# A change to a kernel

A Trainium2 kernel in raw Bass. Each change is traced through the code before it is run; then its result is given, and at the end why.

## The inputs

From the reference program:

~~~python
kernel_name = 'mk_flamingo_gated_d1_seqx_r4_e28f19'
~~~

The reference program's inputs, by name, type and shape:

~~~text
x: float32 [4, 512, 512]
itok_BxS_13_99985: int32 [4, 512]
ctx_2048: float32 [4, 512, 512]
g_xattn: float32 [1]
g_ffn: float32 [1]
L0_ffn_gate_w: float32 [512, 1536]
L0_ffn_up_w: float32 [512, 1536]
L0_ffn_down_w: float32 [1536, 512]
L0_ffn_gate_scale: float32 [1536]
L0_ffn_up_scale: float32 [1536]
L0_ffn_down_scale: float32 [512]
~~~

## The kernel

This version passes the check below. Parts that the changes do not touch are left out, as marked.

~~~python
from contextlib import ExitStack
import concourse.bass as bass
from concourse import mybir
F32, F16, BF16, I32 = mybir.dt.float32, mybir.dt.float16, mybir.dt.bfloat16, mybir.dt.int32
ALU = mybir.AluOpType
ACT = mybir.ActivationFunctionType
AX = mybir.AxisListType
RMAX = bass.bass_isa.ReduceOp.max
ds = bass.ds
P = 128
LN_EPS = 1e-5
VOCAB, EXPERTS = 25000, 4
PER_EXPERT = VOCAB // EXPERTS
X_SCALE = 2.0 ** 11
POW2_MASK = 0x7F800000
FP8_STEP = 2.0 ** 20
FP8_FLOOR = FP8_STEP * 2.0 ** -6 * (1 + 2.0 ** -19)
def build(nc, x, token_ids, ctx, g_xattn, g_ffn, gate_w, up_w, down_w, gate_scale, up_scale, down_scale, out):
    B, S, D = x.shape
    TOK = B * S
    TILES = TOK // P
    E = ctx.shape[0]
    KC = D // P
    INNER = gate_w.shape[1]
    IC = INNER // P
    STEPS = TILES + E - 1
    GROUPS = TOK // 512
    TPG = TILES // GROUPS
    SLABS = 3 * IC
    EARLY = 22
    EARLY_NORMS = 18
    MORE_GU = 26
    LAST_DOWN = 32
# ... lines 34 to 36 left out
    ROUNDS = TILES + STATS1_LEAD + STATS2_LAG
    assert E == EXPERTS and KC == 4 and D == 512 and IC == 3 * KC
    x_rows = x.rearrange("b s d -> (b s) d")
    out_rows = out.rearrange("b s d -> (b s) d")
# ... lines 41 to 45 left out
    with ExitStack() as stack:
        def sb(name, shape, dt):
            return stack.enter_context(nc.sbuf_tensor(name, shape, dt))
        def sem(name):
            return stack.enter_context(nc.semaphore(name))
# ... lines 51 to 124 left out
        us_rows = sb("us_rows", [IC, P], F32)
        gs = sb("gs", [P, IC], F32)
        us = sb("us", [P, IC], F32)
        dsc = sb("dsc", [P, D], F32)
        dsb = sb("dsb", [P, D], F32)
# ... lines 130 to 154 left out
        f_inv = sb("f_inv", [P, IC], F32)
        gate_mul = sb("gate_mul", [P, IC], F32)
        up_mul0 = sb("up_mul0", [P, IC], F32)
        up_mul = sb("up_mul", [P, IC], F32)
        bank = [stack.enter_context(nc.psum_tensor(f"bank{i}", [P, 512], F32)) for i in range(8)]
        Z, HT, XT, Y, X2T, SMALL = bank[0], bank[1], bank[2], bank[3], bank[4], bank[6]
        MT_SECOND = [bank[4], bank[3], bank[5], bank[7]]
        MT_NEXT = [bank[5], bank[7], bank[4]]
        MT_FIRST = [bank[5], bank[7], bank[0], bank[1]]
        ACC = [bank[0], bank[1], bank[2], bank[3]]
        GATE = [bank[5], bank[7]]
        UP = [bank[6], bank[4]]
        M_SUM = 192
# ... lines 168 to 185 left out
        scales_T = sem("scales_T")
        scales_done = sem("scales_done")
        tanh_done = sem("tanh_done")
        gates_done = sem("gates_done")
        ssq_done = sem("ssq_done")
        msum_done = sem("msum_done")
# ... lines 192 to 225 left out
        norm_done = sem("norm_done")
        fchain = sem("fchain")
        norms_read = sem("norms_read")
        b2_done = sem("b2_done")
        pool_f = sem("pool_f")
        binv_done = sem("binv_done")
        fscale_done = sem("fscale_done")
        gate_done = sem("gate_done")
        up_done = sem("up_done")
        sg_done = sem("sg_done")
        fuse_done = sem("fuse_done")
# ... lines 237 to 244 left out
        N_CONSTS = 14
        def slab_tile(g, t):
            v = X2[:, g, :, :, :, :] if isinstance(g, int) else X2[:, ds(g, 1), :, :, :, :]
            pat = "p a k t i -> p (a k t i)" if isinstance(g, int) else "p g a k t i -> p (g a k t i)"
            return v.rearrange(pat).bitcast(F32)[:, t * D:(t + 1) * D]
        def x2_part(tile, part):
            if isinstance(tile, int):
                return X2[:, tile // TPG, part, :, tile % TPG, :]
            return X2[:, ds(tile >> 2, 1), part, :, ds(tile & 3, 1), :].rearrange("p a k b i -> p (a k b) i")
        def x2_group(g, part, k):
            if isinstance(g, int):
                return X2[:, g, part, k, :, :].rearrange("p t i -> p (t i)")
            return X2[:, ds(g, 1), part, k, :, :].rearrange("p g t i -> p (g t i)")
        def slab_slot(n):
            return n % 2 if first_slab(6) <= n < EARLY else n % 4
        def slab_turn(n):
            return sum(slab_slot(m) == slab_slot(n) for m in range(n + 1))
        def slab_before(n):
            return max((m for m in range(n) if slab_slot(m) == slab_slot(n)), default=None)
        def gu_slab(a, k):
            return 2 * KC * a + k if 2 * KC * a + k < EARLY_NORMS else MORE_GU + k - 2
        def down_slab(c):
            return EARLY_NORMS + c if c < 2 * KC else LAST_DOWN + c - 2 * KC
        def experts(s, lo, code):
            if lo % 2 == 0:
                return code & 3, (code >> 2) & 3
            return (s - ((code >> 4) & 15)) & 3, code & 3
        def quantised(lo):
            return 0 if lo < 3 or lo >= STEPS else 1 if 6 <= lo < 12 or 14 <= lo < 18 else 2
        def first_slab(lo):
            return sum(quantised(i) for i in range(lo))
        def slot_of(n, lo, i):
            return slab_slot(n) if isinstance(n, int) else (first_slab(lo) + i) % 2
        def slabs_of(s, lo):
            return [s - lo + first_slab(lo) + i for i in range(quantised(lo))]
        def squared_of(s, lo):
            n = 2 if lo in (4, 5) else quantised(lo) if 6 <= lo < STEPS - 1 else 0
            return [s - lo + max(first_slab(lo) - 2, 0) + i for i in range(n)]
        def is_last_unit(g, c):
            return isinstance(g, int) and g == GROUPS - 1 and c == IC - 1
        def fuse_part(g, c, part):
            return last_parts[:, part, :] if is_last_unit(g, c) else (fh, fl)[part][:, c % 2, :]
        def xs_tile(tile):
            if isinstance(tile, int):
                return xs[:, tile, :]
            return xs[:, ds(tile, 1), :].rearrange("p a d -> p (a d)")
        def ln_col(r, which, i):
            if isinstance(r, int):
                return ln_tab[:, r, which, i:i + 1]
            return ln_tab[:, ds(r, 1), which, i:i + 1].rearrange("p a i -> p (a i)")
        block = stack.enter_context(nc.Block())
        @block.sync
        def _(sp):
# ... lines 298 to 305 left out
            def load_slab(n):
                if slab_before(n) is not None:
                    sp.wait_ge(sum_done, slab_before(n) + 1)
                for a in range(3):
                    for k in range(2 * KC):
                        if n == gu_slab(a, k):
                            src = (gate_v if k < KC else up_v)[:, k % KC, a * 512:(a + 1) * 512]
                for c in range(IC):
                    if n == down_slab(c):
                        src = down_v[:, c, :]
                sp.dma_start(ws[:, slab_slot(n)], src).then_inc(w_in[slab_slot(n)], 16)
# ... lines 317 to 323 left out
        def _(pool):
# ... lines 325 to 350 left out
            def gather(t, done):
                g.indirect_dma_start(out=xs[:, t, :], out_offset=None, in_=x_rows[:],
                                     in_offset=bass.IndirectOffsetOnAxis(ap=order[:, t:t + 1], axis=0)
                                     ).then_inc(done, 16)
            def ln_scalars(r, slot, lo, hi):
                rr = slice(r, r + 1) if isinstance(r, int) else ds(r, 1)
                pool.wait_ge(mv_done, r + 1)
                g.tensor_tensor(ln_tab[:, rr, lo:hi, 0], prep[:, slot:slot + 1, lo:hi, 1], ln_half[:, :, lo:hi],
                                ALU.pow).then_inc(ln_chain, 1)
                pool.wait_ge(ln_chain, r + 1)
                g.tensor_tensor(ln_tab[:, rr, lo:hi, 1], prep[:, slot:slot + 1, lo:hi, 0], ln_tab[:, rr, lo:hi, 0],
                                ALU.mult).then_inc(ln_done, 1)
            def step_scalars(s, tile):
                g.tensor_tensor(step_ln[:, ds(s, 1), :], ln_tab[:, ds(tile, 1), 0, :],
                                mask[:, ds(s, 1)].unsqueeze(2).to_broadcast([P, 1, 2]),
                                ALU.mult).then_inc(step_ln_done, 1)
            def next_scalars(s):
                code = g.value_load(walk[0:1, ds(s, 1)], min_val=0, max_val=4095)
                step_scalars(s + 1, (code >> 4) & 15)
# ... lines 370 to 392 left out
            def round_slab(n, slot):
                pool.wait_ge(big_done, n + 1)
                if not (isinstance(n, int) and n == 0):
                    pool.wait_ge(q_done, n)
                g.tensor_tensor(w_sum[:], ws[:, slot], w_big[:, slot], ALU.add).then_inc(sum_done, 1)
                pool.wait_ge(sum_done, n + 1)
                dst = W8[:, n, :] if isinstance(n, int) else W8[:, ds(n, 1), :].rearrange("p a n -> p (a n)")
                g.tensor_tensor(dst, w_sum[:], w_big[:, slot], ALU.subtract).then_inc(q_done, 1)
            def ffn_norm(i, lo, hi):
                pool.wait_ge(b2_done, i + 1)
                g.tensor_tensor(b_inv[:, lo:hi], b2c[:, lo:hi], mhalf[:, lo:hi], ALU.pow).then_inc(pool_f, 1)
                pool.wait_ge(pool_f, i + 1)
                g.tensor_scalar(f_top[:, lo:hi], b_inv[:, lo:hi], 2.0 ** 15 / 512, None,
                                ALU.mult).then_inc(binv_done, 1)
            def step(s, lo):
                if 1 <= lo < STEPS - 3:
                    pool.wait_ge(ln_done, s + 4)
                    next_scalars(s + 2)
                ln_scalars(s + STATS1_LEAD, lo % 2, 0 if lo + STATS1_LEAD < TILES else 1,
                           2 if lo >= STATS2_LAG else 1)
                slabs = slabs_of(s, lo)
                for i, n in enumerate(slabs):
                    if lo < STEPS - 1 or i == 0:
                        round_slab(n, slot_of(n, lo, i))
# ... lines 417 to 431 left out
            for t in range(TILES):
# ... lines 433 to 439 left out
                g.indirect_dma_start(out=out_rows[:], out_offset=bass.IndirectOffsetOnAxis(
                    ap=order[:, t:t + 1], axis=0), in_=xs[:, t, :], in_offset=None).then_inc(stored, 16)
            pool.wait_ge(stored, 16 * TILES)
        @block.scalar
        def _(act):
            a = nc.scalar
            def squares(e):
                act.wait_ge(ctx_in[e % 2], 16 * (e // 2 + 1))
                if e:
                    act.wait_ge(ssq_done, e)
                a.activation(junk[:], cs[:, e % 2].rearrange("p r d -> p (r d)"), ACT.Square,
                             accum_out=part_ssq[:, e:e + 1]).then_inc(ssq_done, 1)
            def expert_high(e, chunks, banks):
                act.wait_ge(mscale_done, e + 1)
                for k in chunks:
                    act.wait_ge(mT_done, KC * e + k + 1)
                    a.activation(Mh[:, (e * KC + k) * 512:(e * KC + k + 1) * 512], banks[k % len(banks)][:],
                                 ACT.Identity, scale=m_scale[:, e:e + 1]).then_inc(mhi_done, 1)
            def normalise(s, tile):
                act.wait_ge(step_ln_done, s + 1)
                if isinstance(s, int):
                    mul, add = step_ln[:, s, 0:1], step_ln[:, s, 1:2]
                else:
                    mul, add = (step_ln[:, ds(s, 1), i:i + 1].rearrange("p a i -> p (a i)") for i in range(2))
                a.activation(xn[:], xs_tile(tile), ACT.Identity, scale=mul, bias=add).then_inc(xn_done, 1)
            def x_high(s):
                act.wait_ge(xT_done, s + 1)
                a.activation(xTh[:], XT[:], ACT.Copy, scale=X_SCALE).then_inc(xhi_done, 1)
            def normalise2(tile):
                act.wait_ge(ln_done, tile + STATS2_LAG + STATS1_LEAD + 1)
                if not (isinstance(tile, int) and tile == 0):
                    act.wait_ge(x2T_done, tile)
                r = tile + STATS1_LEAD + STATS2_LAG
                a.activation(x2n[:], xs_tile(tile), ACT.Identity, scale=ln_col(r, 1, 0),
                             bias=ln_col(r, 1, 1)).then_inc(x2n_done, 1)
            def x2_high(tile, src):
                act.wait_ge(x2T_done, tile + 1)
                a.activation(x2_part(tile, 0), src[:].rearrange("p (k i) -> p k i", k=KC),
                             ACT.Copy, scale=X_SCALE).then_inc(x2hi_done, 1)
            def slab_abs(n, slot, count, before):
                act.wait_ge(w_in[slot], 16 * count)
                if before is not None:
                    act.wait_ge(q_done, before + 1)
                a.activation(w_big[:, slot], ws[:, slot], ACT.Abs, scale=FP8_STEP).then_inc(abs_done, 1)
            def slab_square(n, slot, count):
                act.wait_ge(q_done, n + 1)
                if not (isinstance(count, int) and count < 2):
                    act.wait_ge(norm_done, count - 1)
                w = W8[:, n, :] if isinstance(n, int) else W8[:, ds(n, 1), :].rearrange("p a n -> p (a n)")
                a.activation(sq[:, slot, :], w, ACT.Square).then_inc(sq_done, 1)
            def scale_down(c):
                act.wait_ge(fscale_done, 1 + c // (2 * KC))
                act.wait_ge(q_done, down_slab(c) + 1)
                w = W8[:, down_slab(c), :]
                a.activation(w, w, ACT.Copy, scale=f_inv[:, c:c + 1]).then_inc(scaled, 1)
# ... lines 495 to 500 left out
            a.activation(tgx[:], gx[:], ACT.Tanh).then_inc(tanh_done, 1)
            a.activation(tgf[:], gf[:], ACT.Tanh).then_inc(tanh_done, 1)
            normalise(0, 0)
            expert_high(1, range(2), MT_SECOND)
            x_high(0)
            expert_high(1, range(2, KC), MT_SECOND)
            squares(2)
            act.wait_ge(walk_done, 1)
            def step(s, lo):
                prev, nxt = lo >= 1, lo < STEPS - 1
                code = a.value_load(walk[0:1, ds(s, 1)], min_val=0, max_val=4095)
                e = code & 3
                if prev:
                    act.wait_ge(hT_done, s)
                    if lo >= 2:
                        act.wait_ge(y_done, s - 1)
                    a.activation(hTh[:], HT[:], ACT.Copy).then_inc(hhi_done, 1)
                if nxt:
                    act.wait_ge(xT_done, s + 1)
                    if lo >= 2:
                        act.wait_ge(x1_done, s - 1)
                    if lo == 0:
                        act.wait_ge(gathered[1], 32)
                    normalise(s + 1, (code >> 4) & 15)
                for i, n in enumerate(slabs_of(s, lo)):
                    slot = slot_of(n, lo, i)
                    if isinstance(n, int):
                        slab_abs(n, slot, slab_turn(n), slab_before(n))
                    else:
                        slab_abs(n, slot, (n - slot) >> 1, n - 2)
                if 1 <= lo < E - 1:
                    expert_high(lo + 1, range(KC - 1), MT_NEXT)
                act.wait_ge(z_done, s + 1)
                if prev:
                    act.wait_ge(h_done, s)
                a.activation(silu_z[:], Z[:], ACT.Silu, scale=z_scale[:, ds(e, 1)]).then_inc(silu_done, 1)
                if nxt:
                    x_high(s + 1)
                if 1 <= lo < E - 1:
                    expert_high(lo + 1, [KC - 1], MT_NEXT)
                if lo >= X2_LAG:
                    x2_high(s - X2_LAG, X2T)
                for i, n in enumerate(squared_of(s, lo)):
                    slab_square(n, (max(first_slab(lo) - 2, 0) + i) % 2, n)
                if lo + 1 >= X2_LAG:
                    normalise2(s + 1 - X2_LAG)
                if lo == 0:
                    squares(3)
            for s in range(6):
                step(s, s)
            with act.Fori(3, 6) as half:
                step(2 * half, 6)
                step(2 * half + 1, 7)
            step(12, 12)
            step(13, 13)
            with act.Fori(7, 9) as half:
                step(2 * half, 14)
                step(2 * half + 1, 15)
            step(STEPS - 1, STEPS - 1)
            def last_h_high():
                act.wait_ge(hT_done, STEPS)
                act.wait_ge(y_done, STEPS - 1)
                a.activation(hTh[:], HT[:], ACT.Copy).then_inc(hhi_done, 1)
            def gate_silu(g, c):
                act.wait_ge(gate_done, g * IC + c + 1)
                if isinstance(g, int) and g == 0 and c % (2 * KC) == 0:
                    act.wait_ge(fscale_done, 1 + c // (2 * KC))
                if not (isinstance(g, int) and g * IC + c < 2):
                    act.wait_ge(fuse_done, g * IC + c - 1)
                a.activation(sg[:, c % 2, :], GATE[c % 2][:], ACT.Silu,
                             scale=gate_mul[:, c:c + 1]).then_inc(sg_done, 1)
            def fuse_high(g, c):
                act.wait_ge(fuse_done, g * IC + c + 1)
                if not (isinstance(g, int) and g * IC + c < 2 or is_last_unit(g, c)):
                    act.wait_ge(down_done, g * IC + c - 1)
                a.activation(fuse_part(g, c, 0), fuse[:, c % 2, :], ACT.Copy).then_inc(fh_done, 1)
            def late_abs(c):
                for n in range(EARLY + 2 * c, min(EARLY + 2 * c + 2, SLABS)):
                    slab_abs(n, slab_slot(n), slab_turn(n), slab_before(n))
            def late_second(c):
                for i in range(2):
                    if 4 <= c < 7:
                        n = MORE_GU + 2 * (c - 4) + i
                        slab_square(n, i, EARLY_NORMS + n - MORE_GU)
                    if 2 <= c < 4:
                        scale_down(KC + 2 * (c - 2) + i)
                    if 7 <= c < 9:
                        scale_down(2 * KC + 2 * (c - 7) + i)
            last_h_high()
            late_abs(0)
            x2_high(TILES - 3, XT)
            gate_silu(0, 0)
            normalise2(TILES - 2)
            scale_down(0)
            fuse_high(0, 0)
            x2_high(TILES - 2, XT)
            normalise2(TILES - 1)
            scale_down(1)
            gate_silu(0, 1)
            x2_high(TILES - 1, XT)
            fuse_high(0, 1)
            late_abs(1)
            scale_down(2)
            scale_down(3)
            def group(g, first, last):
                for c in range(2, IC):
                    gate_silu(g, c)
                    if first:
                        late_abs(c)
                    fuse_high(g, c)
                    if first:
                        late_second(c)
                if not last:
                    for c in range(2):
                        gate_silu(g + 1, c)
                        fuse_high(g + 1, c)
            group(0, True, False)
            with act.Fori(1, GROUPS - 1) as gi:
                group(gi, False, False)
            group(GROUPS - 1, False, True)
        @block.vector
        def _(dve):
            v = nc.vector
            chained = [0]
            def link(ins, s_, count):
                count[0] += 1
                ins.then_inc(s_, 1)
                dve.wait_ge(s_, count[0])
            mcount = [0]
            def expert_scale(e, between=None):
                c = slice(e, e + 1)
                dve.wait_ge(msum_done, e + 1)
                src = X2T[:, 0:1] if e == 0 else SMALL[:, M_SUM + e:M_SUM + e + 1]
                link(v.tensor_scalar(m_sum[:, c], src, 2.0 ** -40, 2.0 ** 80,
                                     ALU.max, ALU.min), mchain, mcount)
                link(v.tensor_scalar(half_exp[:, c], m_sum[:, c].bitcast(I32), 24, None,
                                     ALU.arith_shift_right), mchain, mcount)
                link(v.tensor_scalar(m_exp[:, c], half_exp[:, c], -1.0, float(127 + 77), ALU.mult, ALU.add),
                     mchain, mcount)
                if between is not None:
                    between()
                link(v.tensor_scalar(m_scale[:, c].bitcast(I32), m_exp[:, c], 23, None,
                                     ALU.logical_shift_left), mchain, mcount)
                link(v.reciprocal(m_inv[:, c], m_scale[:, c]), mchain, mcount)
                v.tensor_scalar(z_scale[:, c], m_inv[:, c], 1.0 / X_SCALE, None, ALU.mult)
                v.tensor_scalar(h_scale[:, c], m_scale[:, c], 2.0 ** -24 / X_SCALE, None, ALU.mult)
                v.tensor_tensor(m_inv2[:, c], m_inv[:, c], m_inv[:, c], ALU.mult).then_inc(mscale_done, 1)
            def expert_y_scale(e):
                c = slice(e, e + 1)
                dve.wait_ge(mscale_done, e + 1)
                v.scalar_tensor_tensor(out=y_scale[:, c], in0=m_inv2[:, c], scalar=tgx24[:, 0:1], in1=m_inv[:, c],
                                       op0=ALU.mult, op1=ALU.mult)
            def prepare(slot, lo, hi):
                v.tensor_scalar(prep[:, slot, lo:hi, 0], mv[:, slot, lo:hi, 0], -1.0, None, ALU.mult)
                v.tensor_scalar(prep[:, slot, lo:hi, 1], mv[:, slot, lo:hi, 1], LN_EPS, None,
                                ALU.add).then_inc(mv_done, 1)
            dve.wait_ge(ids_in, 16)
            dve.wait_ge(consts, N_CONSTS)
            for j in range(1, E):
                ins = v.tensor_scalar(cge[:, j], ids[:], float((E - j) * PER_EXPERT), None, ALU.is_ge)
            link(ins, sort_v, chained)
            v.tensor_tensor(onehot[:], cge[:, 1:E + 1, :].rearrange("p e c -> p (e c)"),
                            cge[:, 0:E, :].rearrange("p e c -> p (e c)"), ALU.subtract).then_inc(onehot_done, 1)
            dve.wait_ge(counts_done, 1)
            total = SMALL[:, 64:128]
            link(v.tensor_tensor_scan(incl[:], ones64[:], total, 0.0, ALU.mult, ALU.add), sort_v, chained)
            link(v.tensor_tensor(base[:], incl[:], total, ALU.subtract), sort_v, chained)
            v.tensor_tensor(rank_e[:], SMALL[:, 0:64], base[:], ALU.add).then_inc(rank_read, 1)
            dve.wait_ge(rank_read, 1)
            link(v.tensor_tensor(rank_m[:], rank_e[:], onehot[:], ALU.mult), sort_v, chained)
            link(v.tensor_reduce(rank_f[:], rank_m[:].rearrange("p (e c) -> p c e", e=E), AX.X, ALU.add),
                 sort_v, chained)
            link(v.tensor_copy(rank_i[:], rank_f[:]), sort_v, chained)
            v.tensor_scalar(tile_i[:], rank_i[:], 7, None, ALU.arith_shift_right)
            link(v.tensor_scalar(row_i[:], rank_i[:], P - 1, None, ALU.bitwise_and), sort_v, chained)
            v.tensor_copy(row_f[:], row_i[:])
            v.tensor_copy(tile_f[:], tile_i[:]).then_inc(place_done, 1)
# ... lines 678 to 686 left out
            def copy_order():
                dve.wait_ge(order_mm, 1)
                v.tensor_copy(order[:], SMALL[:, 128:128 + TILES]).then_inc(order_done, 1)
            expert_scale(0, copy_order)
            starts = [base[:, e * TILES:e * TILES + 1] for e in range(1, E)]
            for e in range(1, E):
                ins = v.tensor_scalar(bound[:, e - 1:e], starts[e - 1], float(TOK - 1), float(P * e - P),
                                      ALU.min, ALU.add)
            link(ins, sort_v, chained)
            link(v.tensor_scalar(past[:], step128[:], bound[:, 0:1], None, ALU.is_gt), sort_v, chained)
            link(v.scalar_tensor_tensor(out=past2[:], in0=step128[:], scalar=bound[:, 1:2], in1=past[:],
                                        op0=ALU.is_gt, op1=ALU.add), sort_v, chained)
            link(v.scalar_tensor_tensor(out=e_of[:], in0=step128[:], scalar=bound[:, 2:3], in1=past2[:],
                                        op0=ALU.is_gt, op1=ALU.add), sort_v, chained)
            v.scalar_tensor_tensor(out=pos[:], in0=e_of[:], scalar=-float(P), in1=step_pos[:],
                                   op0=ALU.mult, op1=ALU.add).then_inc(sort_v, 1)
            chained[0] += 1
            dve.wait_ge(sort_v, chained[0])
            v.tensor_scalar(cnt[:], pos[:], starts[0], None, ALU.is_ge).then_inc(sort_v, 1)
            chained[0] += 1
            v.tensor_copy(walk_f[:], e_of[:])
            link(v.scalar_tensor_tensor(out=tile_of[:], in0=step128[:], scalar=1.0 / P, in1=e_of[:],
                                        op0=ALU.mult, op1=ALU.subtract), sort_v, chained)
            link(v.scalar_tensor_tensor(out=walk_f[:, 1:], in0=e_of[:, :-1], scalar=4.0, in1=walk_f[:, 1:],
                                        op0=ALU.mult, op1=ALU.add), sort_v, chained)
            link(v.scalar_tensor_tensor(out=walk_f[:, :-1], in0=tile_of[:, 1:], scalar=16.0, in1=walk_f[:, :-1],
                                        op0=ALU.mult, op1=ALU.add), sort_v, chained)
            link(v.scalar_tensor_tensor(out=walk_f[:, 1:], in0=tile_of[:, :-1], scalar=256.0, in1=walk_f[:, 1:],
                                        op0=ALU.mult, op1=ALU.add), sort_v, chained)
            v.tensor_scalar(last_f[:], tile_of[:, STEPS - 1:STEPS], 64.0, e_of[:, STEPS - 1:STEPS], ALU.mult, ALU.add)
            link(v.tensor_copy(walk[:], walk_f[:]), sort_v, chained)
            v.tensor_scalar(walk_last[:], last_f[:], 4.0, None, ALU.mult).then_inc(walk_done, 1)
            dve.wait_ge(gathered[0], 16)
            v.bn_stats(stats[:, 0, 0, :], xs[:, 0, :]).then_inc(stats_done, 1)
# ... lines 721 to 734 left out
            def expert_low(e, chunks, banks):
                dve.wait_ge(mscale_done, e + 1)
                for k in chunks:
                    w = slice((e * KC + k) * 512, (e * KC + k + 1) * 512)
                    dve.wait_ge(mhi_done, KC * e + k + 1)
                    v.scalar_tensor_tensor(out=Ml[:, w], in0=banks[k % len(banks)][:], scalar=m_scale[:, e:e + 1],
                                           in1=Mh[:, w], op0=ALU.mult, op1=ALU.subtract).then_inc(mlo_done, 1)
            def slab_big(n, slot):
                dve.wait_ge(abs_done, n + 1)
                v.tensor_scalar(w_big[:, slot], w_big[:, slot], FP8_FLOOR, None, ALU.max).then_inc(big_done, 1)
            def tile_stats(slot, which, tile):
                return v.bn_stats(stats[:, slot, which, :], xs_tile(tile))
            def aggregate(r, slot, lo, hi):
                dve.wait_ge(stats_done, r + 1)
                if not (isinstance(r, int) and r < STATS1_LEAD):
                    dve.wait_ge(ln_done, r - 1)
                dve.nop(nofuse=True)
                for i in range(lo, hi):
                    ins = v.bn_aggr(mv[:, slot, i, :], stats[:, slot, i, :])
                ins.then_inc(aggregated, 1)
                dve.wait_ge(aggregated, r + 1)
                dve.nop(nofuse=True)
                prepare(slot, lo, hi)
            def x_low(dst, src, high, ready, n):
                dve.wait_ge(ready, n)
                return v.scalar_tensor_tensor(out=dst, in0=src, scalar=X_SCALE, in1=high, op0=ALU.mult,
                                              op1=ALU.subtract)
            def x2_low(tile, src):
                return x_low(x2_part(tile, 1), src[:].rearrange("p (k i) -> p k i", k=KC), x2_part(tile, 0),
                             x2hi_done, tile + 1)
            def h_low(s, lo):
                dve.wait_ge(hhi_done, s + 1)
                if lo >= 1:
                    dve.wait_ge(y_done, s)
                v.tensor_tensor(hTl[:], HT[:], hTh[:], ALU.subtract).then_inc(hlo_done, 1)
            expert_scale(1)
            expert_low(0, range(KC), MT_FIRST)
            dve.wait_ge(scales_T, 1)
            v.tensor_copy(gs[:], SMALL[:, 160:160 + IC])
            v.tensor_copy(us[:], SMALL[:, 176:176 + IC]).then_inc(scales_done, 1)
            dve.wait_ge(gathered[1], 32)
            tile_stats(1, 0, 1).then_inc(stats_done, 1)
            aggregate(1, 1, 0, 1)
            x_low(xTl[:], XT[:], xTh[:], xhi_done, 1).then_inc(xlo_done, 1)
            def add_expert(s, e, tile, xn_reads):
                dve.wait_ge(y_done, s + 1)
                if xn_reads is not None:
                    dve.wait_ge(xn_done, xn_reads)
                row = xs_tile(tile)
                v.scalar_tensor_tensor(out=row, in0=Y[:], scalar=y_scale[:, ds(e, 1)], in1=row,
                                       op0=ALU.mult, op1=ALU.add).then_inc(x1_done, 1)
            fcount, nread = [0], [0]
            def ffn_norms(norms, a0, a1):
                if a0 == 0:
                    dve.wait_ge(scales_done, 1)
                    dve.wait_ge(norm_done, EARLY_NORMS)
                    v.tensor_copy(late_norms[:, 0:2 * KC], SMALL[:, 4 * KC * KC:4 * KC * KC + 2 * KC])
                for a in range(a0, a1):
                    src = norms[:, (a - a0) * 2 * KC * KC:(a - a0 + 1) * 2 * KC * KC]
                    ins = v.tensor_reduce(col_ssq[:, :, a * KC:(a + 1) * KC],
                                          src.rearrange("p (w k j) -> p w j k", w=2, k=KC), AX.X, ALU.add)
                link(ins, norms_read, nread)
                c = slice(a0 * KC, a1 * KC)
                v.tensor_tensor(nn[:, c], col_ssq[:, 0, c], col_ssq[:, 1, c], ALU.mult)
                link(v.tensor_tensor(gu[:, c], gs[:, c], us[:, c], ALU.mult), fchain, fcount)
                link(v.tensor_tensor(gu2[:, c], gu[:, c], gu[:, c], ALU.mult), fchain, fcount)
                link(v.tensor_tensor(b2[:, c], nn[:, c], gu2[:, c], ALU.mult), fchain, fcount)
                v.tensor_scalar(b2c[:, c], b2[:, c], 1e-30, 1e38, ALU.max, ALU.min).then_inc(b2_done, 1)
            def ffn_scales(i, a0, a1):
                c = slice(a0 * KC, a1 * KC)
                dve.wait_ge(binv_done, i + 1)
                link(v.tensor_scalar(f_scale[:, c].bitcast(I32), f_top[:, c].bitcast(I32), POW2_MASK, None,
                                     ALU.bitwise_and), fchain, fcount)
                v.tensor_scalar(gate_mul[:, c], gs[:, c], 1.0 / X_SCALE, None, ALU.mult)
                link(v.tensor_scalar(up_mul0[:, c], us[:, c], 1.0 / X_SCALE, None, ALU.mult), fchain, fcount)
                v.tensor_tensor(up_mul[:, c], up_mul0[:, c], f_scale[:, c], ALU.mult)
                v.reciprocal(f_inv[:, c], f_scale[:, c]).then_inc(fscale_done, 1)
            def round_stats(s, lo):
                if lo == 0:
                    dve.wait_ge(gathered[3], 48)
                if lo == 3:
                    dve.wait_ge(gathered[4], 48)
                if lo == 6:
                    dve.wait_ge(gathered[5], 96)
                first, last = (0 if lo + STATS1_LEAD < TILES else 1), (2 if lo >= STATS2_LAG else 1)
                slot = lo % 2
                if first == 0:
                    ins = tile_stats(slot, 0, s + STATS1_LEAD)
                if last == 2:
                    dve.wait_ge(x1_done, s - 1)
                    ins = tile_stats(slot, 1, s - STATS2_LAG)
                ins.then_inc(stats_done, 1)
                aggregate(s + STATS1_LEAD, slot, first, last)
            def product_h(s, lo, e):
                dve.wait_ge(silu_done, s + 1)
                if lo >= 1:
                    dve.wait_ge(hT_done, s)
                v.scalar_tensor_tensor(out=h[:], in0=Z[:], scalar=h_scale[:, ds(e, 1)], in1=silu_z[:],
                                       op0=ALU.mult, op1=ALU.mult).then_inc(h_done, 1)
            def first_step(code):
                expert_low(1, range(KC), MT_SECOND)
                tile_stats(2, 0, 2).then_inc(stats_done, 1)
                aggregate(2, 2, 0, 1)
                product_h(0, 0, code & 3)
                x_low(xTl[:], XT[:], xTh[:], xhi_done, 2).then_inc(xlo_done, 1)
                h_low(0, 0)
                expert_scale(2)
                dve.wait_ge(gathered[2], 16)
                tile_stats(3, 0, 3).then_inc(stats_done, 1)
                aggregate(3, 3, 0, 1)
                dve.wait_ge(tanh_done, 2)
                v.tensor_scalar(tgx24[:], tgx[:], 2.0 ** 24, None, ALU.mult).then_inc(gates_done, 1)
                dve.wait_ge(gates_done, 1)
                expert_y_scale(0)
                expert_y_scale(1)
            def step(s, lo, code):
                if lo == 0:
                    return first_step(code)
                prev, nxt = lo >= 1, lo < STEPS - 1
                e, e_prev = experts(s, lo, code)
                tile_prev = (code >> 8) & 15 if lo % 2 == 0 else (s - 1 - e_prev) & 15
                if lo >= 2:
                    h_low(s - 1, lo - 1)
                if lo in (2, 3):
                    round_stats(2 * lo - 4, 2 * lo - 4)
                if lo >= 3:
                    round_stats(s, lo)
                for i, n in enumerate(slabs_of(s, lo)):
                    slab_big(n, slot_of(n, lo, i))
                if lo + 1 < E:
                    expert_y_scale(lo + 1)
                    expert_low(lo + 1, range(KC - 1), MT_NEXT)
                product_h(s, lo, e)
                if nxt:
                    x_low(xTl[:], XT[:], xTh[:], xhi_done, s + 2).then_inc(xlo_done, 1)
                if lo + 1 < E:
                    expert_low(lo + 1, [KC - 1], MT_NEXT)
                if lo >= X2_LAG:
                    x2_low(s - X2_LAG, X2T).then_inc(x2lo_done, 1)
                if lo == STEPS - 1:
                    ffn_norms(SMALL, 0, 2)
                if prev:
                    add_expert(s - 1, e_prev, tile_prev, s + 2 if nxt else None)
                if lo + 2 < E:
                    expert_scale(lo + 2)
                if lo == 2:
                    round_stats(1, 1)
                if lo == 4:
                    v.tensor_scalar(dsb[:], dsc[:], tgf[:, 0:1], None, ALU.mult).then_inc(gates_done, 1)
            def two_steps(half, lo):
                code = v.value_load(walk[0:1, ds(2 * half, 1)], min_val=0, max_val=4095)
                step(2 * half, lo, code)
                if lo < STEPS - 1:
                    step(2 * half + 1, lo + 1, code)
            for half in range(3):
                two_steps(half, 2 * half)
            with dve.Fori(3, 6) as half:
                two_steps(half, 6)
            two_steps(6, 12)
            with dve.Fori(7, 9) as half:
                two_steps(half, 14)
            two_steps(STEPS // 2, STEPS - 1)
            last = v.value_load(walk_last[0:1, 0:1], min_val=0, max_val=4095)
            h_low(STEPS - 1, STEPS - 1)
            dve.wait_ge(x1_done, STEPS - 1)
            tile_stats(1, 1, TILES - 2).then_inc(stats_done, 1)
            aggregate(STEPS + STATS1_LEAD, 1, 1, 2)
            ffn_scales(0, 0, 2)
            def late_slabs(c):
                for n in range(EARLY + 2 * c, min(EARLY + 2 * c + 2, SLABS)):
                    slab_big(n, slab_slot(n))
            def late_norm(c):
                dve.wait_ge(norm_done, EARLY_NORMS + 2 * (c - 4))
                v.tensor_copy(late_norms[:, 2 * KC * (c - 4):2 * KC * (c - 3)],
                              GATE[(c + 1) % 2][:, 0:2 * KC]).then_inc(norm_read, 1)
            def unit_fuse(g, c):
                u = g * IC + c
                dve.wait_ge(up_done, u + 1)
                dve.wait_ge(sg_done, u + 1)
                if not (isinstance(g, int) and g * IC + c < 2):
                    dve.wait_ge(fl_done, u - 1)
                v.scalar_tensor_tensor(out=fuse[:, c % 2, :], in0=UP[c % 2][:], scalar=up_mul[:, c:c + 1],
                                       in1=sg[:, c % 2, :], op0=ALU.mult, op1=ALU.mult).then_inc(fuse_done, 1)
            def unit_low(g, c):
                u = g * IC + c
                if not (isinstance(g, int) and g * IC + c < 2 or is_last_unit(g, c)):
                    dve.wait_ge(down_done, u - 1)
                dve.wait_ge(fh_done, u + 1)
                v.tensor_tensor(fuse_part(g, c, 1), fuse[:, c % 2, :], fuse_part(g, c, 0),
                                ALU.subtract).then_inc(fl_done, 1)
            x2_low(TILES - 3, XT).then_inc(x2lo_done, 1)
            late_slabs(0)
            unit_fuse(0, 0)
            add_expert(STEPS - 1, (last >> 2) & 3, (last >> 8) & 15, None)
            dve.wait_ge(x1_done, STEPS)
            tile_stats(0, 1, TILES - 1).then_inc(stats_done, 1)
            aggregate(STEPS + STATS1_LEAD + 1, 0, 1, 2)
            unit_low(0, 0)
            x2_low(TILES - 2, XT).then_inc(x2lo_done, 1)
            unit_fuse(0, 1)
            x2_low(TILES - 1, XT).then_inc(acc_free, TPG)
            unit_low(0, 1)
            late_slabs(1)
            def group(g, first, last):
                for c in range(2, IC):
                    unit_fuse(g, c)
                    if first and 5 <= c < 8:
                        late_norm(c)
                    unit_low(g, c)
                    if first:
                        late_slabs(c)
                    if first and c == 7:
                        dve.wait_ge(norm_read, 3)
                        ffn_norms(late_norms, 2, 3)
                        ffn_scales(1, 2, 3)
                if not last:
                    unit_fuse(g + 1, 0)
                    unit_low(g + 1, 0)
                for t in range(TPG):
                    if t < TPG - 1 or last:
                        dve.wait_ge(acc_done, g * (TPG - 1) + t + 1)
                    else:
                        dve.wait_ge(down_done, g * IC + IC)
                    v.tensor_tensor(slab_tile(g, t), ACC[t][:], dsb[:], ALU.mult).then_inc(acc_free, 1)
                    if last:
                        dve.wait_ge(acc_free, TPG + g * TPG + t + 1)
                        v.tensor_tensor(xs[:, g * TPG + t, :], xs[:, g * TPG + t, :], slab_tile(g, t),
                                        ALU.add).then_inc(added_last, 1)
                if not last:
                    unit_fuse(g + 1, 1)
                    unit_low(g + 1, 1)
            group(0, True, False)
            with dve.Fori(1, GROUPS - 1) as gi:
                group(gi, False, False)
            group(GROUPS - 1, False, True)
        @block.tensor
        def _(pe):
            t_ = nc.tensor
            def transpose4(dst, src, done):
                for k in range(KC):
                    ins = t_.matmul(dst[:, k * P:(k + 1) * P], src[:, k * P:(k + 1) * P], ident[:],
                                    is_transpose=True, start=(k == 0), stop=(k == KC - 1))
                ins.then_inc(done, 1)
            pe.wait_ge(consts, N_CONSTS)
            pe.wait_ge(onehot_done, 1)
            t_.matmul(SMALL[:, 0:64], below[:], onehot[:], start=True, stop=True)
            t_.matmul(SMALL[:, 64:128], ones[:], onehot[:], start=True, stop=True).then_inc(counts_done, 1)
            def expert_turn(e, chunks, banks):
                pe.wait_ge(ctx_in[e % 2], 16 * (e // 2 + 1))
                for k in chunks:
                    if e == 1 and k == 0:
                        pe.wait_ge(mscale_done, 1)
                    if e == 1 and k >= 2:
                        pe.wait_ge(mlo_done, k - 1)
                    if e >= 2 and k == 0:
                        pe.wait_ge(mlo_done, KC * e)
                    if e >= 2 and k == KC - 1:
                        pe.wait_ge(mlo_done, KC * e + 1)
                    for r in range(KC):
# ... lines 994 to 996 left out
            def expert_sum(e):
                pe.wait_ge(ssq_done, e + 1)
                if e == 1:
                    pe.wait_ge(order_done, 1)
                if e == 2:
                    pe.wait_ge(scales_done, 1)
                if e >= 1:
                    pe.wait_ge(mscale_done, e)
                dst = X2T[:, 0:1] if e == 0 else SMALL[:, M_SUM + e:M_SUM + e + 1]
                t_.matmul(dst, ones32[:], part_ssq[:, e:e + 1], start=True,
                          stop=True).then_inc(msum_done, 1)
# ... lines 1008 to 1028 left out
            def product(dst, e, high, low, done):
                n = 0
                for k in range(KC):
                    mh = Mh[:, ds(e * (KC * 512) + k * 512, 512)]
                    ml = Ml[:, ds(e * (KC * 512) + k * 512, 512)]
                    for lhs, rhs in ((high, mh), (high, ml), (low, mh)):
                        ins = t_.matmul(dst[:], lhs[:, k * P:(k + 1) * P], rhs, start=(n == 0), stop=(n == 3 * KC - 1))
                        n += 1
                ins.then_inc(done, 1)
            def turn_h(s):
                pe.wait_ge(h_done, s + 1)
                transpose4(HT, h, hT_done)
            def turn_x2(tile, dst):
                pe.wait_ge(x2n_done, tile + 1)
                if not (isinstance(tile, int) and tile == 0):
                    pe.wait_ge(x2lo_done, tile)
                transpose4(dst, x2n, x2T_done)
            def product_y(s, e):
                pe.wait_ge(hlo_done, s + 1)
                if not (isinstance(s, int) and s == 0):
                    pe.wait_ge(x1_done, s)
                product(Y, e, hTh, hTl, y_done)
# ... lines 1051 to 1078 left out
            def norms(n, count, slot, dst, col):
                pe.wait_ge(sq_done, count + 1)
                if isinstance(n, int) and n == 0:
                    pe.wait_ge(mscale_done, E)
                for j in range(KC):
                    out_col = dst[:, col + j:col + j + 1] if isinstance(col, int) else dst[:, ds(col + j, 1)]
                    ins = t_.matmul(out_col, sq[:, slot, j * P:(j + 1) * P], ones[:, 0:1], start=True, stop=True)
                ins.then_inc(norm_done, 1)
# ... lines 1087 to 1091 left out
            def late_norms_of(c):
                pe.wait_ge(sg_done, c)
                for i in range(2):
                    norms(MORE_GU + 2 * (c - 5) + i, EARLY_NORMS + 2 * (c - 5) + i, i, GATE[(c + 1) % 2], i * KC)
            def gate_up(g, c):
                a, j = c // KC, c % KC
                if isinstance(g, int) and g == 0 and 6 <= c < 9:
                    pe.wait_ge(norm_read, c - 5)
                for dst, first, free, done in ((GATE, 0, sg_done, gate_done), (UP, KC, fuse_done, up_done)):
                    if not (isinstance(g, int) and g * IC + c < 2):
                        pe.wait_ge(free, g * IC + c - 1)
                    for k in range(KC):
                        w = W8[:, gu_slab(a, first + k), j * P:(j + 1) * P]
                        for part in range(2):
                            ins = t_.matmul(dst[c % 2][:], w, x2_group(g, part, k), start=(k == 0 and part == 0),
                                            stop=(k == KC - 1 and part == 1))
                    ins.then_inc(done, 1)
            def down_tile(g, c, t):
                for part in range(2):
                    ins = t_.matmul(ACC[t][:], fuse_part(g, c, part)[:, t * P:(t + 1) * P], W8[:, down_slab(c), :],
                                    start=(c == 0 and part == 0), stop=(c == IC - 1 and part == 1))
                return ins
            def down(g, c):
                pe.wait_ge(fl_done, g * IC + c + 1)
                if isinstance(g, int) and g == 0:
                    pe.wait_ge(scaled, c + 1)
                for t in range(TPG):
                    if c == 0:
                        pe.wait_ge(acc_free, g * TPG + t + 1)
                    ins = down_tile(g, c, t)
                    if c == IC - 1 and t < TPG - 1:
                        ins.then_inc(acc_done, 1)
                ins.then_inc(down_done, 1)
# ... lines 1125 to 1137 left out
            def group(g, first):
                for c in range(3 if first else 2, IC):
                    gate_up(g, c)
                    if first and 5 <= c < 8:
                        late_norms_of(c)
                    down(g, c - 1)
                gate_up(g + 1, 0)
                down(g, IC - 1)
                gate_up(g + 1, 1)
                down(g + 1, 0)
# ... lines 1148 to 1166 left out
_INS = ["x", "itok_BxS_13_99985", "ctx_2048", "g_xattn", "g_ffn", "L0_ffn_gate_w", "L0_ffn_up_w", "L0_ffn_down_w",
        "L0_ffn_gate_scale", "L0_ffn_up_scale", "L0_ffn_down_scale"]
def kernel(**inputs):
# ... lines 1170 to 1174 left out
    for name in _INS:
        a = np.ascontiguousarray(inputs[name])
        arrays["in_" + name] = a
        args.append(nc.dram_tensor("in_" + name, a.shape, mybir.dt.from_np(a.dtype), kind="ExternalInput").ap())
    args.append(nc.dram_tensor("out_0", inputs["x"].shape, mybir.dt.float32, kind="ExternalOutput").ap())
# ... lines 1180 to 1183 left out
~~~

## The check

Each version is built for the chip and then run in the instruction-level simulator with its race detector on. The run must end, and the outputs must be finite and agree with the reference within bounds. A version can fail by a data race, a semaphore race, a deadlock, NaN or inf, wrong values, a read of memory that it has not written, or a refusal by the build. The simulator fills memory that was never written with NaN and refuses most reads of bytes that still belong to an earlier tile.

## Change 1, to the kernel above

~~~diff
--- before.py
+++ after.py
@@ -563,8 +563,8 @@
                 a.activation(hTh[:], HT[:], ACT.Copy).then_inc(hhi_done, 1)
             def gate_silu(g, c):
                 act.wait_ge(gate_done, g * IC + c + 1)
-                if isinstance(g, int) and g == 0 and c % (2 * KC) == 0:
-                    act.wait_ge(fscale_done, 1 + c // (2 * KC))
+                if isinstance(g, int) and g == 0 and c == 0:
+                    act.wait_ge(gates_done, 2)
                 if not (isinstance(g, int) and g * IC + c < 2):
                     act.wait_ge(fuse_done, g * IC + c - 1)
                 a.activation(sg[:, c % 2, :], GATE[c % 2][:], ACT.Silu,
@@ -584,8 +584,8 @@
                         slab_square(n, i, EARLY_NORMS + n - MORE_GU)
                     if 2 <= c < 4:
                         scale_down(KC + 2 * (c - 2) + i)
-                    if 7 <= c < 9:
-                        scale_down(2 * KC + 2 * (c - 7) + i)
+                    if 8 <= c < 10:
+                        scale_down(2 * KC + 2 * (c - 8) + i)
             last_h_high()
             late_abs(0)
             x2_high(TILES - 3, XT)
@@ -805,8 +805,7 @@
                 dve.wait_ge(binv_done, i + 1)
                 link(v.tensor_scalar(f_scale[:, c].bitcast(I32), f_top[:, c].bitcast(I32), POW2_MASK, None,
                                      ALU.bitwise_and), fchain, fcount)
-                v.tensor_scalar(gate_mul[:, c], gs[:, c], 1.0 / X_SCALE, None, ALU.mult)
-                link(v.tensor_scalar(up_mul0[:, c], us[:, c], 1.0 / X_SCALE, None, ALU.mult), fchain, fcount)
+                dve.wait_ge(gates_done, 2)
                 v.tensor_tensor(up_mul[:, c], up_mul0[:, c], f_scale[:, c], ALU.mult)
                 v.reciprocal(f_inv[:, c], f_scale[:, c]).then_inc(fscale_done, 1)
             def round_stats(s, lo):
@@ -880,6 +879,9 @@
                 if lo == 2:
                     round_stats(1, 1)
                 if lo == 4:
+                    dve.wait_ge(scales_done, 1)
+                    v.tensor_scalar(gate_mul[:], gs[:], 1.0 / X_SCALE, None, ALU.mult)
+                    v.tensor_scalar(up_mul0[:], us[:], 1.0 / X_SCALE, None, ALU.mult)
                     v.tensor_scalar(dsb[:], dsc[:], tgf[:, 0:1], None, ALU.mult).then_inc(gates_done, 1)
             def two_steps(half, lo):
                 code = v.value_load(walk[0:1, ds(2 * half, 1)], min_val=0, max_val=4095)
~~~

### Trace

1. The diff, hunk by hunk:
   - `gate_silu`: for g=0, the waits on `fscale_done` 1 (c=0) and 2 (c=8) become one wait, `gates_done` 2 at c=0. It reads `gate_mul` and GATE, and writes `sg`.
   - `late_second`: `scale_down(8..11)` moves from c=7,8 to c=8,9 on ACT. It touches `W8`, `f_inv`, `scaled`, `fscale_done`.
   - `ffn_scales`: the `gate_mul` and `up_mul0` column writes and one `fchain` link go; `wait_ge(gates_done, 2)` comes. `up_mul`, `f_inv` stay.
   - `step`, lo=4 on DVE: wait `scales_done` 1, write whole `gate_mul` and `up_mul0` [128,12], then the old `dsb` with `gates_done`.

2. Count of `gates_done`. `first_step` increments it once with `tgx24`, and `if lo == 4` once with `dsb`. lo=4 is reached only by `two_steps(2, 4)`, outside both Fori bodies, so the total is 2. Both increments are on DVE, and DVE waits for 1 before going on. A wait for 2 can be met only by the `dsb` increment.

3. Are `gs` and `us` ready at lo=4? Both copies come before the loop, the second with `.then_inc(scales_done,1)`, and VectorE is strict FIFO. The added `dve.wait_ge(scales_done, 1)` covers both reads. Operands are SBUF F32 of equal shape, with an immediate scalar, which is legal. Nothing writes `gate_mul` or `up_mul0` again in the printed lines.

4. Does ACT see `gate_mul`? `gates_done` 2 is on `dsb`, the second instruction after the `gate_mul` write on the same FIFO engine. `gate_silu(0,0)` waits for it, and every later `gate_silu` follows on ACT. All twelve columns are covered, 8 to 11 included. That suspicion closes.

5. Does the removed link leave `up_mul0` or `f_scale` open? `up_mul` reads `f_scale` after its own link, and `up_mul0` after `gates_done` 2. `fcount` is counted in Python, so dropping one increment shifts the wait values with it. Closed by `dve.wait_ge(gates_done, 2)`.

6. Does the move of `scale_down` deadlock? `down(0,8)` needs `scaled` 9. PE issues it after `gate_up(0,9)`. ACT does `gate_silu(0,8)`, `fuse_high(0,8)`, then `scale_down(8)`, `scale_down(9)`. `fuse_high(0,8)` needs `fuse_done` 9 and `down_done` 7, that is `down(0,6)`, which needs only `scaled` 7. `scale_down(8)` needs `fscale_done` 2, given by DVE at c=7, and `q_done` 33. `scale_down(10)` and `(11)` run at c=9, before `down(0,10)` needs `scaled` 11; `fuse_high(0,9)` needs `down_done` 8, which is `down(0,7)`. No cycle. `f_inv` is still guarded by `fscale_done` in `scale_down`.

7. Who else relied on the removed `fscale_done` waits? `up_mul` is written by
   `v.tensor_tensor(up_mul[:, c], up_mul0[:, c], f_scale[:, c], ALU.mult)`, followed by `v.reciprocal(...).then_inc(fscale_done, 1)`. DVE has no wait on `fscale_done`. The reader is `unit_fuse`, also on DVE, with `scalar=up_mul[:, c:c + 1]`. The Trainium skill's VectorE page says the DRAIN does not make a same-engine read-after-write safe and that a compiler treats it as needing a semaphore; it also notes that one intervening DVE op removed the stale read it measured.
   Before the change the order came round through ACT: `fscale_done` 2, then `gate_silu(0,8)`, then `sg_done` 9, which `unit_fuse(0,8)` waits for.

8. Is there another path for u=8 after the change? DVE at c=7 runs `unit_low(0,7)`, `late_slabs(7)` (n from 36, with SLABS=36, so empty), `ffn_norms(late_norms,2,3)`, `ffn_scales(1,2,3)`, then `unit_fuse(0,8)`. Its waits are:
   - `up_done` 9: PE `gate_up(0,8)` waits on `norm_read` 3, `sg_done` 7 and `fuse_done` 7. All of these come before `ffn_scales(1)`. Earlier PE work `down(0,6)` needs `fl_done` 7 and `scaled` 7, also earlier.
   - `sg_done` 9: ACT `gate_silu(0,8)` waits on `gate_done` 9 and `fuse_done` 7. Before it ACT has `fuse_high(0,7)` with `fuse_done` 8, an empty `late_abs(7)`, and `late_second(7)`, which is now empty. Previously `scale_down(8)` there waited for `fscale_done` 2 too.
   - `fl_done` 7: `unit_low(0,6)`, earlier.
   Every one of these can be met before `up_mul[:, 8:12]` has been written. No semaphore orders the write at `ffn_scales(1,2,3)` with the read of column 8. Only one reciprocal stands between them on the queue.

9. Is u=0 open in the same way? `ffn_scales(0,0,2)` is followed by `x2_low(TILES - 3)`, two `slab_big`, then `unit_fuse(0,0)` reading column 0. `sg_done` 1 comes from `gate_silu(0,0)`, now behind `gates_done` 2 from step 4. On ACT, `scale_down(0)`, the next wait on `fscale_done`, comes after that silu. The ACT work before it, `last_h_high`, `late_abs(0)` and `x2_high(13)`, does not require anything after `ffn_scales(0)` in printed lines. The PE lines before `gate_up(0,0)` are partly left out, so a hidden wait could close this one. u=8 lies wholly in printed loops.

10. Does this kernel otherwise leave such pairs to queue order? `link` follows each dependent step in `expert_scale`, `aggregate` waits for its own `stats_done` and `aggregated`, `expert_y_scale` waits for `mscale_done`, and `ffn_scales` here gains a wait for DVE's own `gates_done`. The printed chains are closed by a semaphore even on one engine, which is consistent with a detector that counts same-engine pairs. If it did not, values would probably be right.

11. Weighing: `gate_mul`, `up_mul0`, the semaphore counts and the moved `scale_down` hold. The lost transitive order on `up_mul` is met possibly at u=0 and certainly, by the printed lines, at u=8: a write and a read of the same SBUF columns on VectorE that nothing orders. The forecast is a data race; the remaining chance is that the detector accepts VectorE queue order.

Verdict before the run: it fails with a data race (chance of passing: 17 in 100).

### Result

The version failed with a data race.

~~~text
RaceCondition: Single-core race (core 0)
READ(up_mul) without proper synchronization with prior op WRITE(up_mul) which is DVE instruction #325, but this READ is only synchronized with DVE instructions through #324.
Prior Instruction I-3336 : DVE TensorTensor wait:S[gates_done]>=2 out=[dt.float32@up_mul_set:[[12, 128], [1, 8]]] in=[dt.float32@up_mul0_set:[[12, 128], [1, 8]], dt.float32@f_scale_set:[[12, 128], [1, 8]]] op=AluOpType.mult 
Current Instruction I-3346 : DVE TensorScalarPtr wait:S[sg_done]>=1 out=[dt.float32@cs_set+1024:[[4096, 128], [1, 512]]] in=[dt.float32@bank6_set:[[512, 128], [1, 512]], dt.float32@up_mul_set:[[12, 128], [1, 1]], dt.float32@cs_set:[[4096, 128], [1, 512]]] op0=AluOpType.mult reverse0=False op1=AluOpType.mult reverse1=False apply_transpose=False is_tensor_scalar_addr=False is_scalar_tensor_tensor=True is_tensor_tensor_scan=False negate_second_output=False  update:S[fuse_done]++1
~~~

## Trying a fix

Step 9 found this pair: I-3336, DVE #325, writes eight `up_mul` columns; I-3346 reads column 0 synchronized only through #324. Step 8 adds column 8. A repair must make DVE wait for each write; waiting at the end of `ffn_scales` covers both calls.

~~~diff
--- before.py
+++ after.py
@@ -809,4 +809,5 @@
                 v.tensor_tensor(up_mul[:, c], up_mul0[:, c], f_scale[:, c], ALU.mult)
                 v.reciprocal(f_inv[:, c], f_scale[:, c]).then_inc(fscale_done, 1)
+                dve.wait_ge(fscale_done, i + 1)
             def round_stats(s, lo):
                 if lo == 0:
~~~

The reciprocal follows the `up_mul` write on DVE, so waiting for its increment orders that write before `unit_fuse(0, 0)` or `unit_fuse(0, 8)`. Counts 1 and 2 match the two calls, and the increments already precede the waits, so no cycle arises. The remaining risk is another order that ran through the removed ACT waits and that this race hid; the printed readers of `gate_mul` and `f_inv` remain guarded. Chance of passing: 92 in 100.

The patched version passed the check.

The run confirms that DVE's own wait for `fscale_done` closes both `up_mul` orders; the patched version was not run on a chip. It cures the fault and keeps the change whole. The wait stands earlier than the fault needs: at u=0 `x2_low` and the two `slab_big` operations, which do not read `up_mul`, also wait for the reciprocal. A wait in `unit_fuse` at c=0 and c=8 of group 0 would be narrower at u=0.

## Why change 1 failed

The deciding rule is that DVE queue order does not cover a read after a write; the message and the VectorE page both bear it out. Before the change, ACT's `fscale_done` waits in `gate_silu`, passed on through `sg_done`, protected both reads.

On a chip harm is unclear: the page says one intervening DVE op removes the staleness it measured, and the reciprocal intervenes in both cases.

The trace in hindsight. The forecast was right. Step 7 decided it, and step 8 followed the lost order through every wait before u=8. Step 9 described the pair that was reported, u=0, but left it open for partly omitted PE lines; the message settles that no wait there closes it. Step 11 ranked u=0 "possibly" and u=8 "certainly", yet the message reports u=0 and shows nothing of u=8. Step 10's doubt whether same-engine pairs count is settled too: they do. The patched version guards both calls of `ffn_scales`, so its pass does not show by itself that u=8 would have been reported.

To carry over. When a wait on one engine is removed, moved later or swapped for an earlier event, list every access made before the old increment and check whether a later conflicting access, even on the same engine as the first, got its order only through that wait, directly or by way of a later semaphore.
